# A change to a kernel

A Trainium2 kernel in raw Bass. Each change is traced through the code before it is run; then its result is given, and at the end why.

## The inputs

The reference program's inputs, by name, type and shape:

~~~text
x: float32 [4, 1024, 512]
ctx_1024: float32 [4, 2048, 512]
fside_BxSx1_0: float32 [4, 1024, 1]
L0_attn_wq_w: float32 [512, 512]
L0_attn_wq_b: float32 [512]
L0_attn_wk_w: float32 [512, 512]
L0_attn_wk_b: float32 [512]
L0_attn_wv_w: float32 [512, 512]
L0_attn_wv_b: float32 [512]
L0_attn_vq_w: float32 [512, 512]
L0_attn_vq_b: float32 [512]
L0_attn_vk_w: float32 [512, 512]
L0_attn_vk_b: float32 [512]
L0_attn_vv_w: float32 [512, 512]
L0_attn_vv_b: float32 [512]
L0_attn_wo_w: float32 [512, 512]
L0_attn_wo_b: float32 [512]
L0_xattn_weight: float32 [2048, 512, 2]
L0_xattn_bias: float32 [2048]
L0_ffn_ternary_weight: int32 [512, 512]
L0_ffn_bias: float32 [512]
L0_ffn_act_scale: float32 []
~~~

## The kernel

This version passes the check below. Parts that the changes do not touch are left out, as marked.

~~~python
from contextlib import ExitStack
import concourse.bass as bass
from concourse import mybir
from concourse.alu_op_type import AluOpType as ALU
ACT = mybir.ActivationFunctionType
AX_X = mybir.AxisListType.X
F32 = mybir.dt.float32
F32R = mybir.dt.float32r
BF16 = mybir.dt.bfloat16
I32 = mybir.dt.int32
P = 128
B, S, F = 4, 1024, 512
N = B * S
KC = F // P
HEADS, DH = 32, 16
HALF = S // 2
SCALE = 0.25
PARTS = 2
ROWS = 3 * DH
ROWS_SHIFT = ROWS + PARTS
LANE = 64
QT = S // P
VW = 2 * DH
SLOTS = 2 * HEADS
PAIRS = SLOTS // 2
EPS = 1e-5
ROUND = 1.5 * 2.0 ** 23
QB = 127.0
FINITE = 3.0e38
DMA = 16
def combine(nc, block, sem, mem, x, x_t, room, w_nat, v_t, b_cols, vb_cols, bv_cols, vvb_row, w_hi, w_lo, qk_bias, v_bias, comb_out, bias_out):
    BANKS = 6
    GROUPS = 3 * KC
    with ExitStack() as ctx:
        sb = lambda name, shape, dt: ctx.enter_context(nc.sbuf_tensor(name, shape, dt))
# ... lines 36 to 74 left out
            def term(s, mt, kc):
                return nc.tensor.matmul(bank[(s * KC + mt) % BANKS], wn[s][:, kc, mt * P:(mt + 1) * P],
                                        vt[s][:, kc, :], start=(kc == 0), stop=(kc == KC - 1))
            def group(s, mt):
                if s * KC + mt >= BANKS:
                    pe.wait_ge(comb_out, s * KC + mt - BANKS + 1)
                for kc in range(KC):
                    mm = term(s, mt, kc)
                mm.then_inc(comb, 1)
# ... lines 84 to 145 left out
def load_x_block(sp, x, x_t, i, first):
    sp.dma_start(x["raw"][i][:], x_t.rearrange("(c p) n -> p c n", p=P)[:, :, bass.ds(first, HALF)])\
        .then_inc(x["in"][i], DMA)
def split_x_block(nc, dve, x, i, n, landed):
    dve.wait_ge(x["in"][i], landed)
    nc.vector.tensor_copy(x["hi"][i][:], x["raw"][i][:]).then_inc(x["hi_made"], 1)
    dve.wait_ge(x["hi_made"], n + 1)
    nc.vector.tensor_tensor(x["lo"][i][:], x["raw"][i][:], x["hi"][i][:].bitcast(F32), ALU.subtract)\
        .then_inc(x["made"], 1)
def product3(nc, out, terms, first=True, last=True):
    n = 3 * len(terms)
    i = 0
    for lh, ll, rh, rl in terms:
        for left, right in ((lh, rh), (lh, rl), (ll, rh)):
            mm = nc.tensor.matmul(out, left, right, start=(first and i == 0), stop=(last and i == n - 1))
            i += 1
    return mm
LEAD = 3 * QT
PROJECTED = N // HALF * 3 * KC
OPS = 12 * DMA
MAXES = 2 * PARTS * DMA
def load_op(sp, qk_scr, ops, i, s):
    q, k = [qk_scr[m, :, bass.ds(s * DH, DH), :] for m in range(2)]
    k = k.rearrange("a r (b l n) -> a r b l n", b=2, l=2)
    for lane in range(2):
        r0 = LANE * lane
        for r, (q_part, k_part) in enumerate(((0, 0), (0, 1), (1, 0))):
            rows = slice(r0 + r * DH, r0 + (r + 1) * DH)
            sp.dma_start(ops["q"][i][rows, :, :].bitcast(F32), q[q_part].rearrange("r (b n) -> r b n", b=2))\
                .then_inc(ops["in"][i], DMA)
            sp.dma_start(ops["k"][i][rows, :, :].bitcast(F32), k[k_part, :, :, lane, :]).then_inc(ops["in"][i], DMA)
def store_max(sp, ops, i, b):
    for lane in range(2):
        for part in range(PARTS):
            r = LANE * lane + ROWS + part
            sp.dma_start(ops["q"][i][r:r + 1, b, :].bitcast(F32),
                         ops["max_parts"][i % 2][b][:, part, :].bitcast(F32)).then_inc(ops["max_in"][i][b], DMA)
def score_lane(nc, mem, ops, i, b, t, lane):
    r = slice(LANE * lane, LANE * lane + ROWS)
    return nc.tensor.matmul(mem["pair"][t % 2][:, lane * HALF:(lane + 1) * HALF],
                            ops["q"][i][r, b, t:S:QT], ops["k"][i][r, b, :], start=True, stop=True)
def max_of_unit(nc, dve, mem, ops, b, t, n):
    dve.wait_ge(ops["s1_full"], n + 1)
    nc.vector.tensor_reduce(ops["max"][b][:, t:t + 1], mem["pair"][t % 2][:], AX_X, ALU.max,
                            negate=True).then_inc(ops["maxed"], 1)
def split_max(nc, pool, ops, i, b, n, units, stored=None):
    pool.wait_ge(ops["maxed"], units)
    if stored is not None:
        pool.wait_ge(ops["max_in"][(i - 2) % 4][b], stored)
    pool.sem_inc(ops["waited"], 1)
    m, out = ops["max"][b], ops["max_parts"][i % 2][b]
    nc.gpsimd.tensor_copy(out[:, 0, :], m[:]).then_inc(ops["split_step"], 1)
    pool.wait_ge(ops["split_step"], n + 1)
    nc.gpsimd.tensor_tensor(out[:, 1, :], m[:], out[:, 0, :].bitcast(F32), ALU.subtract).then_inc(ops["split"], 1)
def copy_values(nc, pool, ops, v_sb, s, i):
    values_of = v_sb[:].rearrange("p a f -> p (a f)").rearrange("p (s t d) -> p s t d", s=SLOTS, t=2 * QT)
    pool.sem_inc(ops["waited"], 1)
    nc.gpsimd.tensor_copy(ops["v"][i][:, :, 0:DH], values_of[:, bass.ds(s, 1), :, :]
                          .rearrange("p s t d -> p (s t) d")).then_inc(ops["v_ready"], 1)
def project(nc, block, sem, mem, x, x_t, w_hi, w_lo, qk_bias, v_bias, qk_scr, v_sb, ops, comb_out, bias_out, proj, qk_lo, v_out):
    BLK = N // HALF
    GROUPS = 3 * KC
    UNITS_FROM = BLK - LEAD // GROUPS
    BANKS = 4
    with ExitStack() as ctx:
        sb = lambda name, shape, dt: ctx.enter_context(nc.sbuf_tensor(name, shape, dt))
# ... lines 212 to 268 left out
            def unit(n):
                i, b, t = n // 16, n // QT % 2, n % QT
                if t == 0 and b == 0:
                    pe.wait_ge(ops["in"][i], OPS)
                if n >= 2:
                    pe.wait_ge(ops["maxed"], n - 1)
                score_lane(nc, mem, ops, i, b, t, 0)
                score_lane(nc, mem, ops, i, b, t, 1).then_inc(ops["s1_full"], 1)
# ... lines 277 to 282 left out
        def _(act):
            act.sem_inc(qk_lo, 8)
            act.wait_ge(bias_out, 3)
            with act.Fori(0, BLK // 2) as it:
                for i in range(2):
                    for j in range(2 * KC):
                        act.wait_ge(proj, (it * 2 + i) * GROUPS + j + 1)
                        act.wait_ge(stored[j % 4], ((it * 2 + i) * 2 + j // 4) * (PARTS * DMA) + DMA)
                        nc.scalar.activation(parts[j % 4][:, 0, :], bank[j % BANKS], ACT.Identity,
                                             bias=qk_bias[:, j // KC, j % KC:j % KC + 1]).then_inc(qk_hi, 1)
# ... lines 293 to 325 left out
        def _(pool):
            for b in range(2):
                for i in range(4):
                    pool.sem_inc(ops["max_in"][i][b], DMA)
            pool.wait_ge(v_out, KC + BLK // 2 * KC)
            copy_values(nc, pool, ops, v_sb, 0, 0)
            for n in range(LEAD // QT - 1):
                split_max(nc, pool, ops, n // 2, n % 2, n, n * QT + QT)
def attend(nc, block, sem, mem, qk_scr, v_sb, us_scr, r_scr, on_scr, cw_scr, wo_t, conv_w, x_nat, wo_b, tern_t, norm, late, ops, proj, qk_lo, v_out):
    STEPS = QT
    TILES = 4
    RING = 3
    DEEP = 4
    WIDE_FROM = 2 * STEPS + 5
    with ExitStack() as ctx:
        sb = lambda name, shape, dt: ctx.enter_context(nc.sbuf_tensor(name, shape, dt))
# ... lines 342 to 371 left out
        LAST = SLOTS // 4 - 1
        def load_taps(sp, w):
            sp.dma_start(taps[:], conv_w[bass.ds(w, 1), :, :, :].rearrange("a p (t c) n -> p (a t) (c n)", t=2))\
                .then_inc(taps_in, DMA)
        def score_bank(k, n, j, last):
            wide = (k * STEPS + n - WIDE_FROM) * TILES + j
            if last and wide >= 0:
                return wide_bank[wide % (2 * RING)]
            return s2_bank[(k * (STEPS * TILES) + n * TILES + j) % RING]
# ... lines 381 to 463 left out
            def pv(s, k, n):
                pe.wait_ge(exp_done, s * (STEPS * TILES) + n * TILES + TILES + RING)
                for j in range(TILES):
                    kt = n // 2 + QT // 2 * ((n + j) % 2)
                    mm = nc.tensor.matmul(pv_bank[32 * j:32 * j + 32, :], vop[k % 2][:, j // 2 * QT + kt, :],
                                          probs[n % DEEP][:, j, :], start=(n == 0), stop=(n == STEPS - 1))
                mm.then_inc(pv_step, 1)
# ... lines 471 to 479 left out
                            ready = s * (STEPS * TILES) + n * TILES + j + (2 if cell < 2 else 1)
                            if side == 1 and not (last and ahead >= 4):
                                if unit == QT:
                                    pe.wait_ge(op_in[ahead % 4], (it + ahead // 4 + 1) * OPS)
                                pe.wait_ge(maxed, s * 16 + unit + LEAD - 1)
                                b, t = 1 - unit // QT, unit % QT
                                score_lane(nc, mem, ops, ahead % 4, b, t, (n + 1) % 2)
                                score_lane(nc, mem, ops, ahead % 4, b, t, n % 2).then_inc(s1_full, 1)
                            if n == 0 and j % 2 == 0:
                                pe.wait_ge(max_in[k][j // 2], (it + 1) * MAXES + DMA)
                            s2(k, n, j, last, ready)
                    if n == 1:
                        pe.wait_ge(v_ready, s + 1)
                        pe.wait_ge(pv_out, s + 1)
                    if n > 0:
                        pv(s, k, n - 1)
                    elif not (first and k == 0):
                        pv(s - 1, (k - 1) % 4, STEPS - 1)
            for k in range(4):
                slot(0, k, first=True)
            with pe.Fori(1, LAST) as it:
                for k in range(4):
                    slot(it, k)
            for k in range(4):
                slot(LAST, k, last=True)
            pv(LAST * 4 + 3, 3, STEPS - 1)
        @block.scalar
        def _(act):
            act.sem_inc(exp_done, RING)
            act.sem_inc(pv_step, DEEP)
            act.sem_inc(pv_out, 1)
            for i in range(2):
                act.sem_inc(u_stored[i], DMA)
            def evacuate(s, k, uses):
                act.wait_ge(pv_step, s * STEPS + STEPS + DEEP)
                act.wait_ge(u_stored[k % 2], uses * DMA + DMA)
                nc.scalar.copy(u[k % 2][:], pv_bank).then_inc(pv_out, 1)
            def slots(it, first=False, last=False):
                for k in range(4):
                    s = it * 4 + k
                    for n in range(STEPS):
                        act.wait_ge(pv_step, s * STEPS + n + 1)
                        for j in range(TILES):
                            act.wait_ge(s2_full, s * (STEPS * TILES) + n * TILES + j + 1)
                            nc.scalar.activation(probs[n % DEEP][:, j, :], score_bank(k, n, j, last), ACT.Exp,
                                                 scale=SCALE).then_inc(exp_done, 1)
                            if n == 1 and j == 0 and not (first and k == 0):
                                evacuate(s - 1, (k - 1) % 4, it * 2 + (k - 1) // 2)
            slots(0, first=True)
            with act.Fori(1, LAST) as it:
                slots(it)
            slots(LAST, last=True)
            evacuate(LAST * 4 + 3, 3, LAST * 2 + 1)
        @block.vector
        def _(dve):
            def slot(it, k, first=False, units=16):
                s = it * 4 + k
                for n in range(units):
                    if n % QT == 0:
                        dve.wait_ge(split, s * 2 + n // QT + 2)
                    if n == 2 and k % 2 == 1 and not (first and k == 1):
                        recips(dve, nc, norm, it * 2 + (k - 3) // 2)
                    max_of_unit(nc, dve, mem, ops, 1 - n // QT, n % QT, s * 16 + n + LEAD)
            for k in range(4):
                slot(0, k, first=True)
            with dve.Fori(1, LAST) as it:
                for k in range(4):
                    slot(it, k)
            slot(LAST, 0)
            slot(LAST, 1)
            slot(LAST, 2, units=QT)
            recips(dve, nc, norm, PAIRS - 2)
            dve.wait_ge(late["tern_in"], DMA)
            nc.vector.tensor_scalar(late["tern"][:], late["tern_raw"][:], -1.0, None, ALU.add)\
                .then_inc(late["tern_made"], 1)
            dve.wait_ge(late["wo_in"], DMA)
            dve.wait_ge(late["tern_made"], 1)
            nc.vector.tensor_copy(late["wo_hi"][:], late["wo_raw"][:]).then_inc(late["wo_hi_made"], 1)
            dve.wait_ge(late["wo_hi_made"], 1)
            nc.vector.tensor_tensor(late["wo_lo"][:], late["wo_raw"][:], late["wo_hi"][:].bitcast(F32), ALU.subtract)\
                .then_inc(late["wo_made"], 1)
        @block.gpsimd
        def _(pool):
            def tap_parts(w):
                pool.wait_ge(taps_in, w * DMA + DMA)
                pool.wait_ge(wide_out, w * DMA + DMA)
                pool.sem_inc(waited, 1)
                hi, lo = wide[:, 0:3:2, 0, :], wide[:, 0:3:2, 1, :]
                nc.gpsimd.tensor_copy(hi, taps[:]).then_inc(taps_hi, 1)
                pool.wait_ge(taps_hi, w + 1)
                nc.gpsimd.tensor_tensor(lo, taps[:], hi.bitcast(F32), ALU.subtract).then_inc(taps_lo, 1)
            def both_parts(w):
                hi, lo = wide[:, 1, 0, :], wide[:, 1, 1, :]
                nc.gpsimd.tensor_tensor(both[:], taps[:, 0, :], taps[:, 1, :], ALU.add).then_inc(both_made, 1)
                pool.wait_ge(both_made, w + 1)
                pool.sem_inc(waited, 1)
                nc.gpsimd.tensor_copy(hi, both[:]).then_inc(both_hi, 1)
                pool.wait_ge(both_hi, w + 1)
                pool.wait_ge(taps_lo, w + 1)
                nc.gpsimd.tensor_tensor(lo, both[:], hi.bitcast(F32), ALU.subtract).then_inc(wide_made, 1)
            pool.wait_ge(proj, PROJECTED)
            for i in range(2, 4):
                nc.gpsimd.memset(kop[i][:].bitcast(F32), 1.0).then_inc(ones, 1)
            split_max(nc, pool, ops, 1, 0, 2, LEAD)
            pool.sem_inc(wide_out, DMA)
            pool.sem_inc(norm["parts_stored"], DMA)
            pool.sem_inc(norm["lo_made"], 1)
            def slot(it, k, first=False, last=False):
                s = it * 4 + k
                if not (last and k == 3):
                    pool.wait_ge(pv_step, s * STEPS + DEEP)
                    copy_values(nc, pool, ops, v_sb, s + 1, (k + 1) % 2)
                    use = None if first and k < 1 else (it + (k - 1) // 4) * MAXES + MAXES + DMA
                    split_max(nc, pool, ops, (k + 1) % 4, 1, s * 2 + 3, s * 16 + LEAD + QT, use)
                if k % 2 == 1 and not (first and k == 1):
                    normalise(pool, nc, norm, it * 2 + (k - 3) // 2)
                if k == 0:
                    tap_parts(it)
                if k == 2:
                    both_parts(it)
                if not (last and k >= 2):
                    split_max(nc, pool, ops, (k + 2) % 4, 0, s * 2 + 4, s * 16 + LEAD + 16, it * MAXES + MAXES + DMA)
            for k in range(4):
                slot(0, k, first=True)
            with pool.Fori(1, LAST) as it:
                for k in range(4):
                    slot(it, k)
            for k in range(4):
                slot(LAST, k, last=True)
        return pv_out
def store_out(sp, norm, us_scr, s, i):
    sp.dma_start(us_scr[bass.ds(s, 1), :, :].rearrange("s p n -> p (s n)"), norm["u"][i][:])\
        .then_inc(norm["u_stored"][i], DMA)
def load_pair(sp, norm, us_scr, t):
    for i in range(2):
        sp.wait_ge(norm["u_stored"][i], (t + 1) * DMA + DMA)
    sp.sem_inc(norm["waited"], 1)
    rows = us_scr.rearrange("s (j r) n -> (s j) r n", r=VW)[bass.ds(t * 8, 8), :, :]
    sp.dma_start(norm["sums"][:], rows[:, DH:DH + 1, :].rearrange("a o (h m) -> a (o h) m", m=VW))\
        .then_inc(norm["sums_in"], DMA)
    sp.wait_ge(norm["lo_made"], t + 1)
    sp.sem_inc(norm["waited"], 1)
    sp.dma_start(norm["o"][:], rows[:, 0:DH, :]).then_inc(norm["o_in"], DMA)
def load_recips(sp, norm, r_scr, t):
    rows = r_scr[bass.ds(t * 8, 8), :]
    sp.wait_ge(norm["recips_made"], t + 1)
    sp.sem_inc(norm["waited"], 1)
    sp.dma_start(rows.rearrange("a (h m) -> (a h) m", m=VW), norm["sums"][:]).then_inc(norm["recips_out"], DMA)
    sp.wait_ge(norm["recips_out"], t * DMA + DMA)
    sp.sem_inc(norm["waited"], 1)
    sp.dma_start(norm["den"][:], rows.rearrange("a (o m) -> a o m", o=1).broadcast_to([8, DH, HALF]))\
        .then_inc(norm["o_in"], DMA)
PART_STORES = 4 * DMA
def store_parts(sp, norm, on_scr, two, half):
    sp.wait_ge(norm["lo_made"], two * 2 + half + 2)
    sp.sem_inc(norm["waited"], 1)
    for head in range(2):
        for bl in range(2):
            p0 = 64 * head + VW * bl
            row = (half * 2 + head) * VW
            sp.dma_start(on_scr[:, bass.ds(two, 1), bl, row:row + VW, :].rearrange("a o p n -> p (a o) n"),
                         norm["parts"][p0:p0 + VW, :, :].bitcast(F32)).then_inc(norm["parts_stored"], DMA)
def recips(dve, nc, norm, t):
    dve.wait_ge(norm["sums_in"], t * DMA + DMA)
    nc.vector.reciprocal(norm["sums"][:], norm["sums"][:]).then_inc(norm["recips_made"], 1)
def normalise(pool, nc, norm, t):
    pool.wait_ge(norm["o_in"], t * (2 * DMA) + 2 * DMA)
    nc.gpsimd.tensor_tensor(norm["o"][:], norm["o"][:], norm["den"][:], ALU.mult).then_inc(norm["o_made"], 1)
    pool.wait_ge(norm["o_made"], t + 1)
    pool.wait_ge(norm["parts_stored"], t * PART_STORES + DMA)
    pool.sem_inc(norm["waited"], 1)
    nc.gpsimd.tensor_copy(norm["parts"][:, 0, :], norm["o"][:]).then_inc(norm["hi_made"], 1)
    pool.wait_ge(norm["hi_made"], t + 1)
    nc.gpsimd.tensor_tensor(norm["parts"][:, 1, :], norm["o"][:], norm["parts"][:, 0, :].bitcast(F32), ALU.subtract)\
        .then_inc(norm["lo_made"], 1)
def load_o(sp, late, on_scr, p, n, half):
    b, bl = 2 * p + n % 2, n // 2
    cols = slice(half * (HALF // 2), (half + 1) * (HALF // 2))
    for part, dst in enumerate((late["o_hi"], late["o_lo"])):
        sp.dma_start(dst[:, n % 2 * KC:(n % 2 + 1) * KC, cols].bitcast(F32),
                     on_scr[part, b * KC:(b + 1) * KC, bl, :, cols].rearrange("c p n -> p c n"))\
            .then_inc(late["o_in"][n % 2][half], DMA)
class Steps:
    def __init__(self, engine, sem):
        self.engine, self.sem, self.base, self.n = engine, sem, 0, 0
    def done(self, instruction):
        instruction.then_inc(self.sem, 1)
        self.n += 1
        self.engine.wait_ge(self.sem, self.base + self.n)
def finish(nc, block, sem, attended, mem, us_scr, r_scr, on_scr, cw_scr, norm, late, x_nat, ctx_in, conv_b, z0, ffn_b, act_scale, out):
    TT = S // P
    HF = F // 2
    GATES = (0, 2, 3, 1)
    CONVS = 4 * KC
    TILES = 2 * TT
    RING = 4
    WO_BANKS = (4, 2, 3, 5, 0, 1)
    WO_TILES = ((0, 0), (0, 1), (1, 0), (1, 1), (0, 2), (1, 2), (0, 3), (1, 3)) + \
        tuple((bi, t) for bi in range(2) for t in range(KC, TT))
    ORDER = (tuple(range(TILES)), (0, 1, 2, 3, 4, 5, 8, 9, 6, 10, 11, 7, 12, 13, 14, 15))
    O_AT = ({}, {0: 11, 1: 12, 3: 13, 4: 14, 6: 15})
    R_AT = ({}, {0: 14, 1: 15})
    TURN_AT = ({}, {1: 12, 3: 13, 5: 14, 7: 15})
    FFN_AT = ({}, {0: 11, 3: 12, 4: 13, 6: 14, 8: 15})
    COPY_AT = ({}, {0: 13, 2: 14, 4: 15})
    O_SLOT = {s: s - 6 for s in range(6, CONVS - 3)}
    R_SLOT = {s: s - 4 for s in range(4, CONVS - 3)}
    LAST_BANKS = (7, 4, 5)
    GAP_O, GAP_R, GAP_LAST = {12: 7, 13: 8, 14: 10}, {12: (9, 10), 13: (11,), 15: (12,)}, {13: 9}
    X_AT = {2: 10, 3: 11, 4: 9, 6: 12, 7: 14, 8: 13, 10: 15}
    def wo_tile(pos):
        return WO_TILES[pos]
    def wino_of(p, i):
        return ORDER[p][i] if 0 <= i < TILES and ORDER[p][i] < 2 * KC else None
    def ffn_tile(q):
        return q % 2, q // 4 + (KC if q % 4 < 2 else 0)
    def ffn_of(bi, t):
        return 4 * (t % KC) + (0 if t >= KC else 2) + bi
    place = {}
    def takes(*key):
        place[key] = len(place)
    for p in range(2):
        for i, pos in enumerate(ORDER[p]):
            if i in O_AT[p]:
                takes("ffn", p - 1, O_AT[p][i])
            takes("wo", p, pos)
        for s in range(CONVS):
            if s in O_SLOT:
                takes("ffn", p, O_SLOT[s])
            for slots in (GAP_O, GAP_LAST):
                if s in slots:
                    takes("ffn", p, slots[s])
            if s % 4 >= 2:
                for bi in range(2):
                    takes("ch"[s % 4 - 2], p, s // 4, bi)
    for q in range(11, TILES):
        takes("ffn", 1, q)
    added = {(0, pos): pos for pos in range(TILES)}
    for q in tuple(range(9)) + tuple(X_AT.values()):
        added[(1, q)] = len(added)
    def x2_place(p, q):
        bi, t = ffn_tile(q)
        return place["c" if t >= KC else "h", p, t % KC, bi]
    with ExitStack() as ctx:
        sb = lambda name, shape, dt: ctx.enter_context(nc.sbuf_tensor(name, shape, dt))
        woh, wol, oh, ol, gin = late["wo_hi"], late["wo_lo"], late["o_hi"], late["o_lo"], late["gates"]
        yo = norm["u"]
        yq = [norm["o"], norm["den"]]
        x1 = sb("x1", [P, 2, TT, F + 1], F32)
        over = lambda v, part: nc.alloc_sbuf_tensor_at(f"x_wino{v}{part}", [P, KC, 2, HF], F32R,
                                                       offset=late["first_ops"] + (2 * v + part) * KC * 2 * HF * 4)
        wx = [[over(v, part) if 2 * v + part < 3 else sb(f"x_wino{v}{part}", [P, KC, 2, HF], F32R)
               for part in range(PARTS)] for v in range(3)]
        cw = [sb(f"conv_w{i}", [P, 3, PARTS, KC, P], F32R) for i in range(2)]
        wob, wt = late["wo_bias"], late["tern"]
        ffb = sb("ffn_bias", [P, F], F32)
        z0s = sb("z0s", [P, B, TT], F32)
        cb = sb("conv_bias", [P, CONVS], F32)
        y = [sb(f"y{i}", [P, F], F32) for i in range(RING)]
        xi = [sb(f"x_int{i}", [P, F], BF16) for i in range(2)]
        xit = [sb(f"x_int_t{i}", [P, KC, P], BF16) for i in range(2)]
        ones = sb("ones_sq", [P, P], BF16)
        ident = sb("ident", [P, P], BF16)
        sc = sb("scale", [P, 6], F32)
        stats = sb("stats", [P, RING, 6], F32)
        mv = sb("mean_var", [P, RING, 2], F32)
        veps = sb("var_eps", [P, RING], F32)
        nmean = sb("neg_mean", [P, RING], F32)
        rstd = sb("rstd", [P, RING], F32)
        nmr = sb("neg_mean_rstd", [P, RING], F32)
        power = sb("minus_half", [P, 1], F32)
        eps = sb("eps", [P, 1], F32)
        zero = sb("zero", [P, 1], F32)
        unround = sb("minus_round", [P, 1], F32)
        bank = mem["banks"]
        xw = late["x_first"]
        const_in = sem("const_in")
        z0_in = sem("z0_in")
        cw_in = [sem(f"conv_w_in{i}") for i in range(2)]
        x_in = [sem(f"x_in{i}") for i in range(TILES)]
        x_wob = sem("x_wob_made")
        wo_full = sem("wo_full")
        wo_out = sem("wo_out")
        pad_made = sem("pad_made")
        wx_first = sem("x_wino_first")
        wx_last = sem("x_wino_last")
        wx_hi = sem("x_wino_hi")
        wx_made = sem("x_wino_made")
        c_in = [sem(f"c_in{g}") for g in range(4)]
        conv_full = sem("conv_full")
        gate_in = sem("gate_in")
        gate_out = sem("gate_out")
        cell_made = sem("cell_made")
        tanh_made = sem("tanh_made")
        h_made = sem("h_made")
        y_round = sem("y_round")
        xi_made = sem("xi_made")
        x2b_made = sem("x2b_made")
        tp_full = sem("tp_full")
        tp_out = sem("tp_out")
        ffn_full = sem("ffn_full")
        ffn_out = sem("ffn_out")
        stored = [sem(f"out_stored{i}") for i in range(2)]
        var_made = sem("var_made")
        prep = sem("prep")
        pow_made = sem("pow_made")
        rstd_made = sem("rstd_made")
        normed = sem("normed")
        const_made = sem("const_made")
        link = sem("link")
        def tmp(bi, c, v):
            return gin[:, c % 2, v, bi * HF:(bi + 1) * HF]
        def ffn_bank(p, q):
            return bank[LAST_BANKS[(q - 11) % 3] if p == 1 and q > 11 else 7]
        def x_at(bi, t):
            return x1[:, bi, t, 1:F + 1]
        @block.sync
        def _(sp):
            def load_x(p, bi, t):
                sp.dma_start(x_at(bi, t), x_nat[2 * p + bi, t * P:(t + 1) * P, :]).then_inc(x_in[bi * TT + t], DMA)
            def next_x(q):
                sp.wait_ge(ffn_out, q + 1)
                load_x(1, *ffn_tile(q))
            def load_ctx(p, m, g):
                row = (GATES[g] * KC + m) * P
                sp.dma_start(gin[:, g, :, :], ctx_in[2 * p:2 * p + 2, row:row + P, :].rearrange("b p f -> p b f"))\
                    .then_inc(c_in[g], DMA)
            def load_w(n):
                sp.dma_start(cw[n % 2][:].rearrange("p v a c n -> p (v a c n)").bitcast(F32), cw_scr[n % CONVS])\
                    .then_inc(cw_in[n % 2], DMA)
            def store(p, q):
                bi, t = ffn_tile(q)
                sp.wait_ge(normed, place["ffn", p, q] + 1 + RING)
                sp.dma_start(out[2 * p + bi, t * P:(t + 1) * P, :], yo[q % 2][:]).then_inc(stored[q % 2], DMA)
            def next_o(p, n, half):
                sp.wait_ge(wo_full, p * TILES + (4 * n - 4 if n < 2 else ((2, 7), (4, 8))[n - 2][half]))
                load_o(sp, late, on_scr, p, n, half)
            def first_ctx(p):
                for g in range(2):
                    sp.wait_ge(wx_made, 2 * p * KC + (6, 8)[g])
                    load_ctx(p, 0, g)
            def next_ctx(p, s):
                m, g = s // 4, s % 4
                if m == KC - 1 or g < 2:
                    return
                if g == 2:
                    sp.wait_ge(cell_made, p * KC + m + 1)
                    load_ctx(p, m + 1, 2)
                    sp.wait_ge(tanh_made, p * KC + m + 1)
                    sp.wait_ge(var_made, place["c", p, m, 1] + 1)
                    load_ctx(p, m + 1, 0)
                else:
                    sp.wait_ge(h_made, p * KC + m + 1)
                    load_ctx(p, m + 1, 1)
                    sp.wait_ge(var_made, place["h", p, m, 1] + 1)
                    load_ctx(p, m + 1, 3)
            def convs(p):
                for s in range(CONVS):
                    if s + 2 < CONVS:
                        sp.wait_ge(conv_full, p * CONVS + s + 1)
                        load_w(p * CONVS + s + 2)
                    if s > 0:
                        next_ctx(p, s - 1)
                    if p == 0 and s == 1:
                        store_parts(sp, norm, on_scr, PAIRS // 2 - 1, 1)
                        sp.wait_ge(norm["parts_stored"], PAIRS * PART_STORES + DMA)
                        for half in range(2):
                            next_o(1, 0, half)
                    if p == 0 and s == 4:
                        for half in range(2):
                            next_o(1, 1, half)
                    if s >= 6:
                        store(p, s - 6)
                        if p == 0:
                            next_x(s - 6)
            sp.wait_ge(attended, SLOTS + 1)
            sp.wait_ge(late["cw_stored"], CONVS * DMA + DMA)
            for pos in range(4, 8):
                load_x(0, *wo_tile(pos))
            sp.dma_start(z0s[:], z0).then_inc(z0_in, DMA)
            for pos in range(8, 10):
                load_x(0, *wo_tile(pos))
            for n in range(2, 4):
                next_o(0, n, 0)
            for pos in range(10, TILES):
                load_x(0, *wo_tile(pos))
            load_pair(sp, norm, us_scr, PAIRS - 1)
            for n in range(2, 4):
                next_o(0, n, 1)
            for n in range(2):
                load_w(n)
            for dst, src in ((sc[:, 0:1], act_scale.broadcast_to([P, 1])), (cb[:], conv_b),
                             (ffb[:], ffn_b.broadcast_to([P, F]))):
                sp.dma_start(dst, src).then_inc(const_in, DMA)
            sp.wait_ge(wo_out, 4)
            for g in range(2, 4):
                load_ctx(0, 0, g)
            load_recips(sp, norm, r_scr, PAIRS - 1)
            first_ctx(0)
            convs(0)
            for n in range(CONVS, CONVS + 2):
                sp.wait_ge(conv_full, n - 1)
                load_w(n)
            next_x(10)
            store(0, 10)
            next_x(11)
            sp.wait_ge(var_made, place["h", 0, KC - 1, 1] + 1)
            for g in range(2, 4):
                load_ctx(1, 0, g)
            next_o(1, 2, 0)
# ... lines 890 to 908 left out
        def _(pool):
            G = nc.gpsimd
# ... lines 911 to 913 left out
            def inv_std(*key):
                n = place[key]
                r = n % RING
                pool.wait_ge(var_made, n + 1)
                G.tensor_tensor(veps[:, r:r + 1], mv[:, r, 1:2], eps[:], ALU.add).then_inc(prep, 1)
                pool.wait_ge(prep, n + 1)
                G.tensor_tensor(rstd[:, r:r + 1], veps[:, r:r + 1], power[:], ALU.pow).then_inc(pow_made, 1)
                pool.wait_ge(pow_made, n + 1)
                G.tensor_scalar(nmr[:, r:r + 1], mv[:, r, 0:1], rstd[:, r:r + 1], -1.0, ALU.mult, ALU.mult)\
                    .then_inc(rstd_made, 1)
            def add_wob(p, bi, t):
                pool.wait_ge(x_in[bi * TT + t], (p if (bi, t) in WO_TILES[:KC] else p + 1) * DMA)
                G.tensor_tensor(x_at(bi, t), x_at(bi, t), wob[:], ALU.add).then_inc(x_wob, 1)
            def add_wob_first(i):
                pool.wait_ge(late["x_in"], KC * DMA)
                pool.wait_ge(late["wo_bias_in"], DMA)
                G.tensor_tensor(xw[:, i, :], xw[:, i, :], wob[:], ALU.add).then_inc(x_wob, 1)
            def add_ffb(p, q):
                pool.wait_ge(xi_made, p * TILES + q + 1)
                bi, t = ffn_tile(q)
                G.tensor_tensor(x_at(bi, t), x_at(bi, t), ffb[:], ALU.add).then_inc(x2b_made, 1)
            def pad(p):
                G.tensor_copy(x1[:, :, :, 0:1], z0s[:, 2 * p:2 * p + 2, :].rearrange("p b (t a) -> p b t a", a=1))\
                    .then_inc(pad_made, 1)
            def last_term(p, w):
                bi, c = wo_tile(w)
                pool.wait_ge(normed, place["wo", p, w] + 1 + RING)
                if c >= 2:
                    pool.wait_ge(wx_made, 2 * p * KC + WO_TILES.index((bi, c - 2)) + 1)
                elif p == 1:
                    pool.wait_ge(h_made, KC)
                    pool.wait_ge(tanh_made, KC)
                G.tensor_tensor(tmp(bi, c, 1), x1[:, bi, c, 2:F + 1:2], x1[:, bi, c, 1:F + 1:2], ALU.subtract)\
                    .then_inc(wx_last, 1)
            def wo_stage(p):
                for i, pos in enumerate(ORDER[p]):
                    if p == 0 and 4 <= i + 3 < TILES:
                        add_wob(0, *wo_tile(i + 3))
                    if p == 1 and i in X_AT:
                        add_wob(1, *ffn_tile(X_AT[i]))
                    if i in O_AT[p]:
                        inv_std("ffn", p - 1, O_AT[p][i])
                    if i in R_AT[p]:
                        add_ffb(p - 1, R_AT[p][i])
                    inv_std("wo", p, pos)
                    if wino_of(p, i - 1) is not None:
# ... lines 960 to 1002 left out
        def _(act):
            A = nc.scalar
            act.sem_inc(normed, RING)
            def apply(dst, *key):
                n = place[key]
                r = n % RING
                act.wait_ge(rstd_made, n + 1)
                A.activation(dst, y[r][:], ACT.Identity, bias=nmr[:, r:r + 1], scale=rstd[:, r:r + 1]).then_inc(normed, 1)
            def integers(p, q):
                act.wait_ge(y_round, p * TILES + q + 1)
                if p * TILES + q >= 2:
                    act.wait_ge(tp_full, p * TILES + q - 1)
                A.activation(xi[q % 2][:], yq[q % 2][:], ACT.Identity, bias=unround[:, 0:1]).then_inc(xi_made, 1)
            def copy_turned(p, q):
                act.wait_ge(tp_full, p * TILES + q + 1)
                if p * TILES + q >= 2:
                    act.wait_ge(ffn_full, p * TILES + q - 1)
                A.copy(xit[q % 2][:].rearrange("p c n -> p (c n)"), bank[6].bitcast(BF16)[:, 0:F]).then_inc(tp_out, 1)
            def apply_ffn(p, q):
                n = p * TILES + q
                if n >= 2:
                    act.wait_ge(stored[q % 2], n // 2 * DMA)
                apply(yo[q % 2][:], "ffn", p, q)
            def high_parts(p, w):
                bi, c = wo_tile(w)
                n = 2 * p * KC + w
                if p == 1:
                    act.wait_ge(conv_full, CONVS)
                act.wait_ge(normed, place["wo", p, w] + 1 + RING)
                act.wait_ge(pad_made, p + 1)
                A.copy(wx[1][0][:, c, bi, :], x1[:, bi, c, 1:F + 1:2]).then_inc(wx_hi, 1)
                for v, made in ((0, wx_first), (2, wx_last)):
                    act.wait_ge(made, n + 1)
                    A.copy(wx[v][0][:, c, bi, :], tmp(bi, c, v // 2)).then_inc(wx_hi, 1)
            def wo_stage(p):
                for i, pos in enumerate(ORDER[p]):
                    if i in COPY_AT[p]:
                        copy_turned(p - 1, COPY_AT[p][i])
                    if i in R_AT[p]:
                        integers(p - 1, R_AT[p][i])
                    if i in O_AT[p]:
                        apply_ffn(p - 1, O_AT[p][i])
                    apply(x_at(*wo_tile(pos)), "wo", p, pos)
                    if wino_of(p, i - 1) is not None:
                        high_parts(p, wino_of(p, i - 1))
# ... lines 1048 to 1101 left out
        def _(pe):
            def turn(p, q):
                n = p * TILES + q
                pe.wait_ge(xi_made, n + 1)
                if n > 0:
                    pe.wait_ge(tp_out, n)
                for kc in range(KC):
                    mm = nc.tensor.transpose(bank[6].bitcast(BF16)[:, kc * P:(kc + 1) * P],
                                             xi[q % 2][:, kc * P:(kc + 1) * P], ident[:])
                mm.then_inc(tp_full, 1)
# ... lines 1112 to 1124 left out
            def wo_stage(p):
                for pos in range(TILES):
                    if pos in FFN_AT[p]:
                        ffn(p - 1, FFN_AT[p][pos])
                    if pos in TURN_AT[p]:
                        turn(p - 1, TURN_AT[p][pos])
                    bi, t = wo_tile(pos)
                    n = bi + (2 if t >= KC else 0)
# ... lines 1133 to 1141 left out
            def conv_block(p, s, c):
                n = p * CONVS + s
                into = (mem["pair"][s % 2][:, 0:HALF], bank[4 + s % 2], mem["pair"][s % 2][:, HALF:2 * HALF])
                if s == 0:
                    pe.wait_ge(wx_made, 2 * p * KC + WO_TILES.index((1, c)) + 1)
                for v in range(3):
                    mm = product3(nc, into[v], [
                        (cw[n % 2][:, v, 0, c, :], cw[n % 2][:, v, 1, c, :],
                         wx[v][0][:, c, :, :].rearrange("p b i -> p (b i)"),
                         wx[v][1][:, c, :, :].rearrange("p b i -> p (b i)"))], c == 0, c == KC - 1)
                if c == KC - 1:
                    mm.then_inc(conv_full, 1)
# ... lines 1154 to 1185 left out
        def _(dve):
            V = nc.vector
            steps = Steps(dve, link)
            def start_norm(source, *key):
                n = place[key]
                r = n % RING
                dve.wait_ge(normed, n + 1)
                source(y[r][:])
                steps.done(V.bn_stats(stats[:, r, :], y[r][:]))
                V.bn_aggr(mv[:, r, :], stats[:, r, :]).then_inc(var_made, 1)
            def rounded(p, q):
                n = p * TILES + q
                bi, t = ffn_tile(q)
                dve.wait_ge(normed, x2_place(p, q) + 1 + RING)
                if n >= 2:
                    dve.wait_ge(xi_made, n - 1)
                steps.done(V.tensor_scalar(yq[q % 2][:], x_at(bi, t), sc[:, 2:3], QB, ALU.mult, ALU.min))
                V.tensor_scalar(yq[q % 2][:], yq[q % 2][:], -QB, ROUND, ALU.max, ALU.add).then_inc(y_round, 1)
            def out_of_wo(p, pos):
                bi, t = wo_tile(pos)
                def source(dst):
                    dve.wait_ge(wo_full, p * TILES + pos + 1)
                    dve.wait_ge(x_wob, added[p, ffn_of(bi, t) if p else pos] + 1)
                    x = xw[:, pos, :] if p == 0 and pos < KC else x_at(bi, t)
                    V.tensor_tensor(dst, bank[WO_BANKS[pos % 6]], x, ALU.add).then_inc(wo_out, 1)
                    dve.wait_ge(wo_out, p * TILES + ORDER[p].index(pos) + 1)
                start_norm(source, "wo", p, pos)
            def out_of_ffn(p, q):
                bi, t = ffn_tile(q)
                def source(dst):
                    dve.wait_ge(ffn_full, p * TILES + q + 1)
                    dve.wait_ge(x2b_made, p * TILES + q + 1)
                    V.scalar_tensor_tensor(out=dst, in0=ffn_bank(p, q), scalar=sc[:, 5:6], in1=x_at(bi, t),
                                           op0=ALU.mult, op1=ALU.add).then_inc(ffn_out, 1)
                    dve.wait_ge(ffn_out, p * TILES + q + 1)
                start_norm(source, "ffn", p, q)
            def first_term(p, w):
                bi, c = wo_tile(w)
                dve.wait_ge(normed, place["wo", p, w] + 1 + RING)
                dve.wait_ge(pad_made, p + 1)
                if c >= 2:
                    dve.wait_ge(wx_made, 2 * p * KC + WO_TILES.index((bi, c - 2)) + 1)
                elif p == 1:
                    dve.wait_ge(h_made, KC)
                    dve.wait_ge(tanh_made, KC)
                    dve.wait_ge(conv_full, CONVS)
                V.tensor_tensor(tmp(bi, c, 0), x1[:, bi, c, 0:F:2], x1[:, bi, c, 1:F + 1:2], ALU.subtract)\
                    .then_inc(wx_first, 1)
            def low_parts(p, w):
                bi, c = wo_tile(w)
                n = 2 * p * KC + w
                dve.wait_ge(wx_hi, 3 * n + 1)
                V.tensor_tensor(wx[1][1][:, c, bi, :], x1[:, bi, c, 1:F + 1:2], wx[1][0][:, c, bi, :].bitcast(F32),
                                ALU.subtract)
                dve.wait_ge(wx_first, n + 1)
                for i, v in enumerate((0, 2)):
                    dve.wait_ge(wx_hi, 3 * n + 2 + i)
                    low = V.tensor_tensor(wx[v][1][:, c, bi, :], tmp(bi, c, v // 2), wx[v][0][:, c, bi, :].bitcast(F32),
                                          ALU.subtract)
                low.then_inc(wx_made, 1)
            def wo_stage(p):
                for i, pos in enumerate(ORDER[p]):
                    if i in O_AT[p]:
                        out_of_ffn(p - 1, O_AT[p][i])
                    if i in R_AT[p]:
                        rounded(p - 1, R_AT[p][i])
                    out_of_wo(p, pos)
                    if p == 0 and i == 9:
# ... lines 1254 to 1260 left out
            def constants():
                dve.wait_ge(const_in, 3 * DMA)
                steps.done(V.tensor_scalar(sc[:, 1:2], sc[:, 0:1], 1e-5, None, ALU.max))
                steps.done(V.reciprocal(sc[:, 2:3], sc[:, 1:2]))
                steps.done(V.tensor_scalar(sc[:, 3:4], sc[:, 1:2], FINITE, None, ALU.min))
                steps.done(V.tensor_tensor(sc[:, 4:5], sc[:, 0:1], sc[:, 0:1], ALU.is_equal))
                steps.done(V.tensor_tensor(sc[:, 5:6], sc[:, 3:4], sc[:, 4:5], ALU.mult))
# ... lines 1268 to 1304 left out
                            def source(dst):
                                steps.done(V.tensor_tensor(dst, value, x_at(bi, t), ALU.add))
# ... lines 1307 to 1320 left out
_INS = ["x", "x_t", "wq", "wk", "wv", "vq_t", "vk_t", "vv_t", "wq_b", "wk_b", "wv_b", "vq_b", "vk_b", "vv_b",
        "wo_t", "wo_b", "conv_w", "conv_b", "z0", "ctx", "tern_t", "ffn_b", "act_scale"]
def build(nc, a, out):
    scr = lambda name, shape, dt: nc.dram_tensor(name, shape, dt, kind="Internal").ap()
# ... lines 1325 to 1329 left out
    with ExitStack() as ctx:
        pair = [ctx.enter_context(nc.psum_tensor(f"psum{i}", [P, 2 * HALF], F32)) for i in range(4)]
# ... lines 1332 to 1336 left out
        with nc.sbuf_tensor("values", [P, N // P, F], F32) as v_sb, ExitStack() as early:
            first_ops = (nc.sbuf_base + 31) // 32 * 32
            sb = lambda name, shape, dt: early.enter_context(nc.sbuf_tensor(name, shape, dt))
            sem = lambda name: early.enter_context(nc.semaphore(name))
# ... lines 1341 to 1360 left out
            with ExitStack() as weights:
                sb = lambda name, shape, dt: weights.enter_context(nc.sbuf_tensor(name, shape, dt))
# ... lines 1363 to 1379 left out
            with ExitStack() as keep:
                sb = lambda name, shape, dt: keep.enter_context(nc.sbuf_tensor(name, shape, dt))
                sem = lambda name: keep.enter_context(nc.semaphore(name))
# ... lines 1383 to 1400 left out
                late = {
# ... lines 1402 to 1411 left out
                    "wo_bias": keep.enter_context(nc.sbuf_tensor("wo_bias", [P, F], F32)),
                    "tern": keep.enter_context(nc.sbuf_tensor("tern", [P, KC, F], BF16)),
# ... lines 1414 to 1427 left out
def kernel(**inputs):
# ... lines 1429 to 1432 left out
    L = "L0_attn_"
# ... lines 1434 to 1454 left out
    for name in _INS:
        v = np.ascontiguousarray(arrays[name])
        given[f"in_{name}_dram"] = v
        aps[name] = nc.dram_tensor(f"in_{name}_dram", v.shape, mybir.dt.from_np(v.dtype), kind="ExternalInput").ap()
    out = nc.dram_tensor("out_0_dram", (B, S, F), F32, kind="ExternalOutput").ap()
# ... lines 1460 to 1463 left out
~~~

## The check

Each version is built for the chip and then run in the instruction-level simulator with its race detector on. The run must end, and the outputs must be finite and agree with the reference within bounds. A version can fail by a data race, a semaphore race, a deadlock, NaN or inf, wrong values, a read of memory that it has not written, or a refusal by the build. The simulator fills memory that was never written with NaN and refuses most reads of bytes that still belong to an earlier tile.

## Change 1, to the kernel above

~~~diff
--- before.py
+++ after.py
@@ -677,16 +677,16 @@
     WO_TILES = ((0, 0), (0, 1), (1, 0), (1, 1), (0, 2), (1, 2), (0, 3), (1, 3)) + \
         tuple((bi, t) for bi in range(2) for t in range(KC, TT))
     ORDER = (tuple(range(TILES)), (0, 1, 2, 3, 4, 5, 8, 9, 6, 10, 11, 7, 12, 13, 14, 15))
-    O_AT = ({}, {0: 11, 1: 12, 3: 13, 4: 14, 6: 15})
-    R_AT = ({}, {0: 14, 1: 15})
-    TURN_AT = ({}, {1: 12, 3: 13, 5: 14, 7: 15})
-    FFN_AT = ({}, {0: 11, 3: 12, 4: 13, 6: 14, 8: 15})
-    COPY_AT = ({}, {0: 13, 2: 14, 4: 15})
+    O_AT = ({}, {1: 11, 2: 12, 4: 13, 5: 14, 7: 15})
+    R_AT = ({}, {1: 14, 2: 15})
+    TURN_AT = ({}, {1: 12, 4: 13, 6: 14, 8: 15})
+    FFN_AT = ({}, {0: 11, 4: 12, 5: 13, 7: 14, 9: 15})
+    COPY_AT = ({}, {1: 13, 3: 14, 5: 15})
     O_SLOT = {s: s - 6 for s in range(6, CONVS - 3)}
     R_SLOT = {s: s - 4 for s in range(4, CONVS - 3)}
     LAST_BANKS = (7, 4, 5)
     GAP_O, GAP_R, GAP_LAST = {12: 7, 13: 8, 14: 10}, {12: (9, 10), 13: (11,), 15: (12,)}, {13: 9}
-    X_AT = {2: 10, 3: 11, 4: 9, 6: 12, 7: 14, 8: 13, 10: 15}
+    X_AT = {2: 10, 4: 11, 3: 9, 6: 12, 8: 14, 7: 13, 10: 15}
     def wo_tile(pos):
         return WO_TILES[pos]
     def wino_of(p, i):
~~~

### Trace

1. Hunk, in order. `O_AT` shifts the second-pass slots of ffn 11..15 on Pool, ACT and DVE to i = 1, 2, 4, 5, 7, and changes `place`. `R_AT` moves rounding of 14 and 15 to i = 1, 2. `TURN_AT` puts transposes of 13, 14, 15 (bank 6) at PE pos 4, 6, 8. `FFN_AT` puts ffn 12..15 (bank 7) at pos 4, 5, 7, 9. `COPY_AT` puts copies 13, 14, 15 at i = 1, 3, 5. `X_AT` becomes `{2: 10, 4: 11, 3: 9, 6: 12, 8: 14, 7: 13, 10: 15}`; it governs Pool's `add_wob` and the table `added` used in DVE's waits on `x_wob`.

2. Does the ring numbering stay consistent? `place` is filled by looping over `ORDER[p]` with `O_AT` ahead of "wo". Pool, ACT and DVE each test `i in O_AT[p]` before their "wo" call. With M = place of wo 0: M+1 ffn 11, M+2 wo 1, M+3 ffn 12, M+4 wo 2, M+5 wo 3, M+6 ffn 13, M+7 wo 4, M+8 ffn 14, M+9 wo 5. All three engines follow this order, so the ring of 4 rows holds.

3. Can PE and ACT block each other? PE: ffn 11, wo 0, turn 12, wo 1, wo 2, wo 3, ffn 12, turn 13, wo 4, ffn 13, wo 5, turn 14, and so on. ACT at i = 1 runs copy 13, which needs `tp_full` >= 14, hence turn 13 at PE pos 4. Bank 7 must be empty for ffn 12; DVE drains ffn 11 at i = 1 after wo 0, and neither needs ACT's i = 1 work. Turn 14 needs `xi_made` >= 15 and `tp_out` >= 14, both from ACT i = 1. Copy 14 at i = 3 releases ffn 14 at pos 7, drained at DVE i = 5. Copy 15 at i = 5 needs turn 15 at pos 8, behind wo 6 and wo 7; their banks 4 and 2 belonged to wo 0 and wo 1, drained by i = 1. No cycle shows. The inner waits of `ffn` and PE's wo code are partly left out.

4. Are x reloads available to Pool? `next_x(q)` waits `ffn_out` >= q + 1. Pool adds 11 at i = 4 (drained at i = 1), 13 at i = 7 (drained at i = 4), 14 at i = 8 (drained at i = 5). The later SP lines are left out; the printed ones leave room.

5. Does `added` still number the adds as Pool issues them? It has 16 entries for pass 0, then (1, 0..8) as 16..24, then `tuple(X_AT.values())`. A dict yields insertion order: 10, 11, 9, 12, 14, 13, 15. So 10 is 25, 11 is 26, 9 is 27, 12 is 28, 14 is 29, 13 is 30, 15 is 31. Pool goes by `if p == 1 and i in X_AT`, i ascending: i = 2 adds 10 (count 26), i = 3 adds 9 (27), i = 4 adds 11 (28), i = 6 adds 12 (29), i = 7 adds 13 (30), i = 8 adds 14 (31), i = 10 adds 15 (32). Before the change insertion order and ascending order agreed.

6. Who waits on the wrong number? `out_of_wo` waits `x_wob >= added[p, ffn_of(bi, t)] + 1`. Position 6 is tile (0, 3), and ffn_of = 4*3 + 2 + 0 = 14. DVE waits for 30, which Pool's add of tile 13, (1, 7), satisfies. The add of tile 14 brings 31. Position 5, tile (1, 2), is q = 11: DVE waits for 27, met by the add of 9, whereas its own is 28.

7. Does another wait cover position 6? ORDER[1] puts it at i = 8, the index at which Pool adds 14. After that add Pool's next work is `inv_std("wo", 1, 6)`, which waits for the `var_made` produced by DVE after reading x. So no later Pool signal can precede the read; earlier Pool signals prove nothing about the add. `normed` and `wo_full` do not depend on it. The `x_in` wait sits on Pool alone, so even the reload DMA is not ordered before DVE's read.

8. Position 5 has a similar gap at i = 5 against Pool's i = 4 add. Left-out DVE low-part calls might order it indirectly, so the finding does not need it. Tiles 9 and 13 are used at positions 14 and 15 with waits too high by one (28 and 31), met by Pool at i = 4 and i = 8; harmless.

9. Forecast: the re-keyed tables trace without a cycle, but out-of-order keys in `X_AT` make `added` disagree with Pool. DVE reads `x_at(0, 3)` with nothing ordering Pool's in-place write of the same bytes. Wrong sums could follow, but the unordered access is met first. All `x_wob` increments come from Pool, so the fault is a data race rather than a semaphore race.

Verdict before the run: it fails with a data race (chance of passing: 4 in 100).

### Result

The version failed with a data race.

~~~text
RaceCondition: Single-core race (core 0)
READ(x1) without proper synchronization with prior op WRITE(x1) which is Pool instruction #714, but this READ is only synchronized with Pool instructions through #713.
Prior Instruction I-7621 :  PL TensorTensor wait:S[x_in10]>=32 out=[dt.float32@x1_set+5131:[[8208, 128], [1, 512]]] in=[dt.float32@x1_set+5131:[[8208, 128], [1, 512]], dt.float32@wo_bias_set:[[512, 128], [1, 512]]] op=AluOpType.add  update:S[x_wob_made]++1
Current Instruction I-11364 : DVE TensorTensor wait:S[x_wob_made]>=27 out=[dt.float32@y0_set:[[512, 128], [1, 512]]] in=[dt.float32@psum0_set+512:[[1024, 128], [1, 512]], dt.float32@x1_set+5131:[[8208, 128], [1, 512]]] op=AluOpType.add  update:S[wo_out]++1
~~~

## Trying a fix

Step 8 found it, from step 5's count: `x1_set+5131` is tile (1, 2), q = 11; Pool #714, waiting `x_in10`, is its add, the 28th, while DVE waits `x_wob_made` >= 27. `X_AT` written in ascending keys repairs `added` for every tile, step 6's included.

~~~diff
--- before.py
+++ after.py
@@ -687,5 +687,5 @@
     LAST_BANKS = (7, 4, 5)
     GAP_O, GAP_R, GAP_LAST = {12: 7, 13: 8, 14: 10}, {12: (9, 10), 13: (11,), 15: (12,)}, {13: 9}
-    X_AT = {2: 10, 4: 11, 3: 9, 6: 12, 8: 14, 7: 13, 10: 15}
+    X_AT = {2: 10, 3: 9, 4: 11, 6: 12, 7: 13, 8: 14, 10: 15}
     def wo_tile(pos):
         return WO_TILES[pos]
~~~

The mapping of index to tile stays, so Pool issues the same adds. `added` now gives 9, 11, 13 and 14 the numbers 26, 27, 29 and 30, and DVE waits for 28 at tile 11 and 31 at tile 14. Those adds precede the Pool work that needs DVE's reads, so no cycle shows. The remaining risk is a second fault of the shifted tables in lines left out, or in the order of SP's reloads. Chance of passing: 86 in 100.

The patched version passed the check.

The run confirms that the patch cures the fault: it ended with no race or deadlock, which bears out the forecast, though the patched version was not run on a chip. Position 6's wait was mended with the other and never reported by itself. Every moved slot stays; only the written key order changes. `tuple(X_AT.values())` still depends on that order, so sorting by key there would be the sturdier place to mend.

## Why change 1 failed

Where one engine makes all the increments in order, a counting wait by itself covers a write only if its number is at least that write's place in that order. The rule comes from the code and the message. Before the change the keys of `X_AT` were written in ascending order, which made the table and Pool's loop agree. The Trainium skill's architecture overview says engines run in parallel and are ordered only by semaphores, so a chip could read `x1` before the bias add or during it.

The trace in hindsight. Steps 5 and 6 decided it, and their counts hold. Step 9 builds on `x_at(0, 3)`, while the message names `x_at(1, 2)`, which step 8 set aside because of left-out calls.

The result settles that doubt: they do not order this read after Pool's add. The printed waits agree. Before wo 5 at M+9, DVE needs `normed` M+10, which less RING covers places through M+5, wo 3, before Pool's add at i = 4.

Step 3 on PE and step 4 on reloads rested partly on left-out lines. The patched version keeps all the moved slots and passes, so neither hid a fault that this check finds.

To carry over. When a schedule table is reordered, compare the order in which its values are enumerated to number semaphore waits with the order in which the producer looks up its keys. Recount each wait against the producer's increments.
